# A change to a kernel

A Trainium2 kernel in raw Bass. Each change is traced through the code before it is run; then its result is given, and at the end why.

## The inputs

From the reference program:

~~~python
kernel_name = 'mk_gnn_preln_d1_gnn_r8_ca77dd'
_drawn_inputs = setup_inputs
def setup_inputs(seed: int=0):
    np.random.seed(seed)
    _w = jnp.asarray
    def _rec_inputs():
        import jax
        import jax.numpy as jnp
        _gk = jax.random.key(seed)
        x = -0.000202 + 1 * jax.random.normal(jax.random.fold_in(_gk, 1), (6250, 128), jnp.float32)
        src = jax.random.randint(jax.random.fold_in(_gk, 2), (200000,), 0, 6250, jnp.int32)
        dst = jnp.minimum((6250 * jax.random.uniform(jax.random.fold_in(_gk, 3), (200000,)) ** 2.0).astype(jnp.int32), 49999)
        _o = jnp.argsort(dst, stable=True)
        src = src[_o]
        dst = dst[_o]
        edge_attr_20 = jax.random.uniform(jax.random.fold_in(_gk, 11), (200000, 20), jnp.float32, 0.0, 1)
        edge_weight1 = jax.random.uniform(jax.random.fold_in(_gk, 13), (200000, 1), jnp.float32, 0.0, 1)
        return (x, src, dst, edge_attr_20, edge_weight1)
    x, src, dst, edge_attr_20, edge_weight1 = _rec_inputs()
    def _L0_gnn_setup():
        import jax, jax.numpy as jnp
        import numpy as np
        N_ATOMS = 6250
        N_PAIRS = 200000
        F = 128
        NF = 128
        RBF = 20
        LOG2 = float(np.log(2.0))
        def shifted_softplus(x):
            return jax.nn.softplus(x) - LOG2
        key = jax.random.key(seed)
        ks = jax.random.split(key, 12)
        inv = lambda n: 1.0 / np.sqrt(n)
        return {'atomic_embedding': jax.random.normal(ks[0], (N_ATOMS, F), jnp.float32), 'pair_indices': jax.random.randint(ks[1], (2, N_PAIRS), 0, N_ATOMS, jnp.int32), 'f_ij': jax.random.uniform(ks[2], (N_PAIRS, RBF), jnp.float32), 'f_ij_cutoff': jax.random.uniform(ks[3], (N_PAIRS, 1), jnp.float32), 'W_in': jax.random.normal(ks[4], (F, NF), jnp.float32) * inv(F), 'W_f1': jax.random.normal(ks[5], (RBF, NF), jnp.float32) * inv(RBF), 'b_f1': jnp.zeros((NF,), jnp.float32), 'W_f2': jax.random.normal(ks[6], (NF, NF), jnp.float32) * inv(NF), 'b_f2': jnp.zeros((NF,), jnp.float32), 'W_o1': jax.random.normal(ks[7], (NF, F), jnp.float32) * inv(NF), 'b_o1': jnp.zeros((F,), jnp.float32), 'W_o2': jax.random.normal(ks[8], (F, F), jnp.float32) * inv(F), 'b_o2': jnp.zeros((F,), jnp.float32)}
    _L0_gnn_all = _L0_gnn_setup()
    _L0_gnn_in = {k: v for k, v in _L0_gnn_all.items() if k in ('W_in', 'W_f1', 'b_f1', 'W_f2', 'b_f2', 'W_o1', 'b_o1', 'W_o2', 'b_o2')}
    del _L0_gnn_all
    return {'x': x, 'src': src, 'dst': dst, 'edge_attr_20': edge_attr_20, 'edge_weight1': edge_weight1, 'L0_gnn_W_in': _L0_gnn_in['W_in'], 'L0_gnn_W_f1': _L0_gnn_in['W_f1'], 'L0_gnn_b_f1': _L0_gnn_in['b_f1'], 'L0_gnn_W_f2': _L0_gnn_in['W_f2'], 'L0_gnn_b_f2': _L0_gnn_in['b_f2'], 'L0_gnn_W_o1': _L0_gnn_in['W_o1'], 'L0_gnn_b_o1': _L0_gnn_in['b_o1'], 'L0_gnn_W_o2': _L0_gnn_in['W_o2'], 'L0_gnn_b_o2': _L0_gnn_in['b_o2']}
def setup_inputs(seed=0):
    import zlib
    import numpy as np
    out = dict(_drawn_inputs(seed))
    spreads = {'L0_gnn_b_f1': (0.0, 0.1),
     'L0_gnn_b_f2': (0.0, 0.1),
     'L0_gnn_b_o1': (0.0, 0.1),
     'L0_gnn_b_o2': (0.0, 0.1)}
    factors = {}
    for name, (base, spread) in spreads.items():
        noise = np.random.default_rng([zlib.crc32(name.encode()), seed]).standard_normal(out[name].shape)
        drawn = base * np.exp(spread * noise) if base else spread * noise
        out[name] = jnp.asarray(drawn.astype(out[name].dtype))
    for name, factor in factors.items():
        out[name] = (out[name] * factor).astype(out[name].dtype)
    return out
~~~

## The kernel

This version passes the check below. Parts that the changes do not touch are left out, as marked.

~~~python
from contextlib import ExitStack
import math
import concourse.bass as bass
from concourse import mybir
P = 128
T = 4
# ... lines 7 to 17 stand in the diff
    N, F = x.shape
    E, RBF = edge_attr.shape
    NCH = -(-E // CE)
# ... lines 21 to 23 left out
    G = -(-NCH // P)
    rows_of = [min(P, NCH - g * P) for g in range(G)]
    NB = -(-N // P)
    NLAST = N - (NB - 1) * P
    NQ = -(-NB // 4)
    EB = 3
# ... lines 30 to 33 left out
    NU = NCH // U
    NPE = NU * len(ON_PE)
# ... lines 36 to 42 stand in the diff
    dst_rows = nc.dram_tensor("dst_rows", (NCH, CE), bf16, kind="Internal").ap()
    ctx = ExitStack()
    with ctx:
        def sb(name, shape, dt=fp32):
            return ctx.enter_context(nc.sbuf_tensor(name, shape, dt))
        def sem(name):
            return ctx.enter_context(nc.semaphore(name))
        def high_half(words):
            return words.bitcast(bf16).rearrange("p (n two) -> p n two", two=2)[:, :, 1]
        ident = sb("ident", [P, P])
        ones = sb("ones", [P, P])
        ones_bf = sb("ones_bf", [P, P], bf16)
# ... lines 55 to 61 stand in the diff
        w_in = sb("w_in", [P, F])
        KA = T * RBF
# ... lines 64 to 73 left out
        bf2_mid = sb("bf2_mid", [P, F], bf16)
# ... lines 75 to 81 stand in the diff
        rstd = sb("rstd", [P, NB])
# ... lines 83 to 102 stand in the diff
        dst_rel = region5[:, G * CE // 2:G * CE].bitcast(bf16).rearrange("p (g e) -> p g e", g=G)
        payload = region5[:, 0:2 * T * PC].rearrange("p (h t c) -> p h t c", h=2, t=T)
# ... lines 105 to 108 left out
        region6 = sb("region6", [P, max(ZB * F, 4 * EB * F) + G * 2 * P])
# ... lines 110 to 118 stand in the diff
        spread = sb("spread", [P, G])
        src_col = sb("src_col", [P, G * P, T])
# ... lines 121 to 123 left out
        base_row = sb("base_row", [1, G * P], i32)
# ... lines 125 to 134 stand in the diff
        rank_max = sb("rank_max", [P, 1])
        attr = sb("attr", [P, 4, T * RBF])
        dst_b = sb("dst_b", [P, 4, CE], bf16)
        src_b = sb("src_b", [P, 4, CE], i16)
        xwin = sb("xwin", [P, 4, F])
# ... lines 140 to 152 stand in the diff
        s_chunks = [sem("src_loaded"), sem("dst_loaded"), sem("cutoff_loaded")]
# ... lines 154 to 162 left out
        s_tr = sem("hT_in_psum")
# ... lines 164 to 186 left out
        s_attr = [sem(f"attr_loaded{k}") for k in range(4)]
# ... lines 188 to 192 left out
        s_scat = [sem(f"scattered{t}") for t in range(T)]
        s_aTp = sem("attrT_in_psum")
        s_aT = sem("attrT_ready")
        s_hp = sem("hidden_in_psum")
# ... lines 197 to 199 left out
        s_h = sem("hidden_ready")
# ... lines 201 to 207 stand in the diff
        s_idx = sem("targets_ready")
        s_xgp = sem("xg_in_psum")
        s_xg = sem("xg_ready")
        s_fp = sem("filter_in_psum")
        s_msg = sem("message_ready")
        s_sp = sem("sums_in_psum")
        s_s = sem("sums_ready")
# ... lines 215 to 217 left out
        s_binps = sem("binned_in_psum")
        s_binned = sem("binned_ready")
        s_node = sem("in_node_ready")
        s_dense = sem("node_sums_in_psum")
        s_accT = sem("node_sums_added")
# ... lines 223 to 248 left out
        def known(c):
            return type(c) is int
        def on_pe(u, k):
            return k % U in ON_PE and (not known(u) or 0 <= u * U + k < NU * U)
        def exists(u, k):
            return not known(u) or 0 <= u * U + k < NCH
        def pool_chunk(u, k):
            return exists(u, k) and not on_pe(u, k)
        def pe_until(u, k):
            if known(u):
                return sum(1 for c in range(min(u * U + k + 1, NU * U)) if c % U in ON_PE)
            q, r = divmod(k, U)
            return (u + q) * len(ON_PE) + sum(1 for n in ON_PE if n <= r)
        def pool_until(u, k):
            if known(u):
                return max(0, min(u * U + k + 1, NCH)) - pe_until(u, k)
            q, r = divmod(k, U)
            return (u + q) * (U - len(ON_PE)) + (r + 1 - sum(1 for n in ON_PE if n <= r))
        def wait(eng, semaphore, value):
            if not known(value) or value > 0:
                eng.wait_ge(semaphore, value)
        def after(eng, semaphore, u, k):
            wait(eng, semaphore, u * U + k + 1)
        def after_slot(eng, semaphores, u, k):
            if not known(u) or u * U + k >= 0:
                wait(eng, semaphores[k % 4], (u * (U // 4) + k // 4 + 1) * 16)
        def src_rows_until(u, k):
            if known(u):
                return sum(1 for c in range(k % 4, u * U + k + 1, 4) if c % U not in ON_PE or c >= NU * U)
            q, r = divmod(k, U)
# ... lines 279 to 296 stand in the diff
            for u in range(FIRST_PEELED):
                for k in range(U):
                    step(u, k)
# ... lines 300 to 306 stand in the diff
            for i in range(-2, 6):
                step(i, i % 4)
# ... lines 309 to 315 stand in the diff
        def past(eng, semaphore, c, per=1):
            if not known(c) or c >= 0:
                eng.wait_ge(semaphore, c * per + per)
        def past_slot(eng, semaphores, c, slot, dmas=1):
            if not known(c) or c >= 0:
                eng.wait_ge(semaphores[slot], (c - slot) * (4 * dmas) + 16 * dmas)
# ... lines 322 to 330 left out
        def _(sp):
# ... lines 332 to 388 left out
            def edge_rows(c):
# ... lines 390 to 395 stand in the diff
                    if exists(u, n):
# ... lines 397 to 399 left out
                        sp.dma_start(attr[:, slot, :], edge_rows(c).rearrange("(p t) k -> p (t k)", t=T)).then_inc(s_attr[slot], 16)
                        after(sp, s_oh, u, n - 4)
# ... lines 402 to 408 stand in the diff
                    if exists(u, n):
# ... lines 410 to 412 left out
                        if known(u) and u * U + n == 0:
# ... lines 414 to 419 stand in the diff
                after_parts()
                def step(i, m):
                    c, slot = i + 2, (m + 2) % 4
# ... lines 423 to 429 stand in the diff
                        sp.sem_inc(s_sp_go, 1)
# ... lines 431 to 436 stand in the diff
# ... lines 437 to 445 left out
        def _(pool):
# ... lines 447 to 468 left out
            def scatter(t, slot):
                pool.sem_inc(s_go, 1)
                nc.gpsimd.indirect_dma_start(
                    out=acc[t], out_offset=bass.IndirectOffsetOnAxis(ap=target[:, slot, t:t + 1], axis=0),
                    in_=summed[:, slot, t * F:(t + 1) * F], in_offset=None,
                    compute_op=ALU.add).then_inc(s_scat[t], 16)
            def hybrid_scatters():
                def step(u, k):
                    n = k - 1
                    if pool_chunk(u, n):
                        wait(pool, s_idx, pool_until(u, n))
                        wait(pool, s_s, pool_until(u, n))
                        for t in range(T):
                            wait(pool, s_scat[t], 16 * (pool_until(u, n) - 1))
# ... lines 483 to 522 left out
        def _(act):
# ... lines 524 to 564 left out
            def softplus(z, a, steps, value):
                nc.scalar.activation(a, z, ACT.Abs).then_inc(steps[0], 1)
                act.wait_ge(steps[0], value)
# ... lines 568 to 587 stand in the diff
                        after(act, s_hp, u, n)
# ... lines 589 to 593 left out
                    if exists(u, n):
                        after(act, s_xgp, u, n)
                        after(act, s_msg, u, n - 2)
                        for t in range(T):
# ... lines 598 to 603 stand in the diff
                    if pool_chunk(u, n):
# ... lines 605 to 619 stand in the diff
                        past(act, s_h, c - 2)
                        softplus(hidden_ps, hidden_exp[:, odd, :], (s_size, s_exp, s_log), c + 1)
                    c, slot, odd = i, m, m % 2
                    if there(c):
                        past_slot(act, s_gath, c, slot, T)
                        past(act, s_msg, c - 2)
                        for t in range(T):
# ... lines 627 to 638 stand in the diff
# ... lines 639 to 654 left out
        def _(dve):
            chain = [0]
            def link(ins):
                chain[0] += 1
                ins.then_inc(s_chain, 1)
                dve.wait_ge(s_chain, chain[0])
            V = nc.vector
            V.memset(ones[:, :], 1.0)
            V.memset(attrT[64:96, :, :], 1.0).then_inc(s_ones, 1)
# ... lines 664 to 670 stand in the diff
            link(V.tensor_tensor(row_in_window[:, :], row_in_window[:, :], past_second[:, :], ALU.add))
# ... lines 672 to 674 left out
            V.tensor_scalar(spare_row[:, :], row_no[:, 0:1], float(N), None, ALU.add).then_inc(s_const, 1)
# ... lines 676 to 809 left out
# ... lines 810 to 827 stand in the diff
            def combine(odd):
                V.scalar_tensor_tensor(hidden[:, odd, :], hidden_ps, 0.0, hidden_exp[:, odd, :], ALU.max, ALU.add).then_inc(s_h, 1)
# ... lines 830 to 842 stand in the diff
                        after(dve, s_xgp, u, n - 2)
                        V.tensor_scalar(onehot[0:KW, n % 2, :], dst_b[0:KW, n % 4, :], row_in_window[0:KW, 0:1], None,
                                        ALU.is_equal).then_inc(s_oh, 1)
# ... lines 846 to 851 stand in the diff
                        wait(dve, s_sp, pool_until(u, n - 2))
                        duplicates(u * U + n, n % 4, same[:, n % 2, :])
# ... lines 854 to 878 stand in the diff
                        after(dve, s_msg, u, n)
                        V.tensor_copy(payload[:, h, :, 3 * F:PC], digits[:, bass.ds(kk, 1), :, :].rearrange("p o t d -> p (o t) d"))
                        V.tensor_tensor(middle, whole, top(0), ALU.subtract).then_inc(s_mid, 1)
                        wait(dve, s_mid, kk + 1)
                        V.tensor_tensor(low, middle, top(1), ALU.subtract).then_inc(s_pay, 1)
                    if on_pe(u, k - 2):
# ... lines 885 to 913 stand in the diff
                        past(dve, s_fp, c - 2)
                        combine(odd)
                    c, slot, odd = i, m, m % 2
                    if there(c):
                        past_slot(dve, s_srcb, c, slot)
                        past(dve, s_sp, c - 2)
# ... lines 920 to 936 stand in the diff
            dve.wait_ge(s_res, 1)
            def add_up(q):
                n, h = len(piece(q)) * F, q % 4
                dve.wait_ge(s_ald[h], 16 * T * (q // 4 + 1))
                V.tensor_tensor(acc_sb[:, h, 0, 0:n], acc_sb[:, h, 0, 0:n], acc_sb[:, h, 1, 0:n], ALU.add).then_inc(s_add01, 1)
# ... lines 942 to 979 left out
        def _(pe):
# ... lines 981 to 1047 left out
            for j in range(2 * T):
# ... lines 1049 to 1056 stand in the diff
                ins.then_inc(s_hp, 1)
            def filter_product(odd):
                MM(ps[2], ones_bf[:, :], bf2_parts[:, :, :].rearrange("p t f -> p (t f)"), start=True, stop=False, skip_group_check=True)
                for t in range(T):
                    ins = MM(ps[2][:, t * F:(t + 1) * F], hidden[:, odd, t * P:(t + 1) * P], w_f2[:, :],
                             start=False, stop=(t == T - 1), skip_group_check=True)
# ... lines 1063 to 1108 stand in the diff
                    n = k
                    if exists(u, n):
# ... lines 1111 to 1113 left out
                        for t in range(T):
                            ins = MM(ps[3][:, t * F:(t + 1) * F], onehot[0:KW, n % 2, t * P:(t + 1) * P],
                                     high_half(xwin[0:KW, n % 4, :]), start=True, stop=True)
                        ins.then_inc(s_xgp, 1)
# ... lines 1118 to 1123 stand in the diff
                    if pool_chunk(u, n):
# ... lines 1125 to 1139 stand in the diff
                        past(pe, s_h, c - 1)
                        hidden_product(odd)
                    c, odd = i, m % 2
                    if there(c):
# ... lines 1144 to 1156 stand in the diff
                    n, h = len(piece(q)), q % 2
# ... lines 1158 to 1160 left out
                    for j in range(n):
                        ins = TR(ps[2 + h][:, j * P:(j + 1) * P], total[:, h, j * F:(j + 1) * F], ident[:, :])
                    ins.then_inc(s_tp, 1)
# ... lines 1164 to 1180 left out
def kernel(**inputs):
# ... lines 1182 to 1187 left out
    for name in _INS:
        a = _np.ascontiguousarray(inputs[name])
        arrays[f"in_{name}_dram"] = a
        args.append(nc.dram_tensor(f"in_{name}_dram", a.shape, _mybir.dt.from_np(a.dtype), kind="ExternalInput").ap())
    shape = arrays["in_x_dram"].shape
    args.append(nc.dram_tensor("out_dram", shape, _mybir.dt.float32, kind="ExternalOutput").ap())
# ... lines 1194 to 1196 left out
~~~

## The check

Each version is built for the chip and then run in the instruction-level simulator with its race detector on. The run must end, and the outputs must be finite and agree with the reference within bounds. A version can fail by a data race, a semaphore race, a deadlock, NaN or inf, wrong values, a read of memory that it has not written, or a refusal by the build. The simulator fills memory that was never written with NaN and refuses most reads of bytes that still belong to an earlier tile.

## Change 1, to the kernel above

~~~diff
--- before.py
+++ after.py
@@ -7,11 +7,13 @@
 CE = P * T
 W = 42
 KW = 3 * W
-U = 8
-ON_PE = (3, 7)
+U = 16
+ON_PE = (3, 7, 11, 15)
 BINS = 16
 CAP = 64
-FIRST_PEELED = 3
+FIRST_PEELED = 2
+SLOTS = 4
+FW = P + 1
 def gnn_kernel(nc, x, src, dst, edge_attr, cutoff, W_in, W_f1, b_f1, W_f2, b_f2, W_o1, b_o1, W_o2, b_o2, out):
     fp32, bf16, fp16, i32, i16 = (mybir.dt.float32, mybir.dt.bfloat16, mybir.dt.float16, mybir.dt.int32, mybir.dt.int16)
     ALU, ACT, AX = mybir.AluOpType, mybir.ActivationFunctionType, mybir.AxisListType
@@ -36,7 +38,8 @@
     NL = NB * P // BINS
     JT = BINS * CAP // P
     PC = 3 * F + 2
-    assert NU >= FIRST_PEELED + 2 and NL <= 512 and NPE % 8 == 0
+    NQU = len(ON_PE)
+    assert NU >= FIRST_PEELED + 2 and NL <= 512 and NPE % 4 == 0 and NQU % SLOTS == 0 and JT == 2 * SLOTS and F == P
     acc = [nc.dram_tensor(f"acc{t}", (ACC_ROWS, F), fp32, kind="Internal").ap() for t in range(T)]
     xw_parts = nc.dram_tensor("xw_parts", (3, N, F), fp32, kind="Internal").ap()
     src_rows = nc.dram_tensor("src_rows", (NCH, CE), i16, kind="Internal").ap()
@@ -55,7 +58,9 @@
         column_no = sb("column_no", [P, P])
         row_no = sb("row_no", [P, 1])
         is_row = sb("is_row", [P, 3])
-        earlier = sb("earlier", [P, P])
+        weight = sb("weight", [P, 1])
+        weight_limit = sb("weight_limit", [P, 1])
+        weight_bits = sb("weight_bits", [P, 1], i32)
         later_bf = sb("later_bf", [P, P], bf16)
         counting = sb("counting", [P, BINS * CAP], fp16)
         spare_row = sb("spare_row", [P, 1])
@@ -75,7 +80,6 @@
         bf2_rest = sb("bf2_rest", [P, F])
         bf2_sum = sb("bf2_sum", [P, F])
         bf2_parts = sb("bf2_parts", [P, T, F], bf16)
-        xs = sb("xs", [P, NB, F])
         stats = sb("stats", [P, NB, 6])
         meanvar = sb("meanvar", [P, NB, 2])
         std = sb("std", [P, NB])
@@ -83,20 +87,25 @@
         region1 = sb("region1", [P, max(3 * G * CE, BINS * NL)])
         chunk_f = region1[:, 0:3 * G * CE].rearrange("p (k g e) -> p k g e", k=3, g=G)
         accT = region1[:, 0:BINS * NL].rearrange("p (b l) -> p b l", b=BINS)
-        region2 = sb("region2", [P, max(NB * F, 4 * T * EB * F, 14 * CE)])
+        pe_src, local_i, bit_i = (region1[:, k * NPE * T:(k + 1) * NPE * T].bitcast(i32).rearrange("p (n t) -> p n t", t=T) for k in range(3))
+        bin_f = region1[:, 3 * NPE * T:4 * NPE * T].rearrange("p (n t) -> p n t", t=T)
+        assert 4 * NPE * T <= G * CE
+        region2 = sb("region2", [P, max(NB * F, 4 * T * EB * F, 14 * CE + 2 * T)])
         normed = region2[:, 0:NB * F].rearrange("p (b f) -> p b f", f=F)
-        hidden_exp, hidden, xg, message, same = (
-            region2[:, k * 2 * CE:(k + 1) * 2 * CE].rearrange("p (h e) -> p h e", h=2) for k in range(5))
-        summed = region2[:, 10 * CE:14 * CE].rearrange("p (s e) -> p s e", s=4)
+        hidden_exp, hidden, xg, same = (
+            region2[:, k * 2 * CE:(k + 1) * 2 * CE].rearrange("p (h e) -> p h e", h=2) for k in range(4))
+        message = region2[:, 14 * CE - 6 * CE:14 * CE - 4 * CE + 2 * T].rearrange("p (h t c) -> p h t c", h=2, t=T)
+        summed = region2[:, 10 * CE + 2 * T:14 * CE + 2 * T].rearrange("p (s e) -> p s e", s=4)
         acc_sb = region2[:, 0:4 * T * EB * F].rearrange("p (h t n) -> p h t n", h=4, t=T)
         region3 = sb("region3", [P, max(2 * G * CE, T * BINS * CAP, T * NPE * BINS // 2)])
         chunk_i = region3[:, 0:2 * G * CE].bitcast(i32).rearrange("p (k g e) -> p k g e", k=2, g=G)
         in_bin = region3[:, 0:T * NPE * BINS // 2].bitcast(bf16).rearrange("p (t n b) -> p t n b", t=T, b=BINS)
         place = region3[:, 0:T * BINS * CAP].bitcast(bf16).rearrange("p (h t n) -> p h t n", h=2, t=T)
         hid_o = region3[:, 0:2 * EB * F].rearrange("p (h n) -> p h n", h=2)
-        region4 = sb("region4", [P, max(2 * 4 * 3 * F, JT * PC, 4 * T * F)])
-        parts = region4[:, 0:2 * 4 * 3 * F].rearrange("p (h k b f) -> p h k b f", h=2, k=3, b=4)
-        binned = region4[:, 0:JT * PC].bitcast(bf16).rearrange("p (h j c) -> p h j c", h=2, j=JT)
+        parts = sb("parts", [P, 2, 3, 4, F])
+        region4 = sb("region4", [P, max(NB * F, SLOTS * JT * PC // 2, 4 * T * F)])
+        xs = region4[:, 0:NB * F].rearrange("p (b f) -> p b f", f=F)
+        binned = region4[:, 0:SLOTS * JT * PC // 2].bitcast(bf16).rearrange("p (h j c) -> p h j c", h=SLOTS, j=JT)
         gathered = region4[:, 0:4 * T * F].rearrange("p (s t f) -> p s t f", s=4, t=T)
         region5 = sb("region5", [P, max(G * CE, 2 * T * PC, 2 * EB * F)])
         src_16 = region5[:, 0:G * CE // 2].bitcast(i16).rearrange("p (g e) -> p g e", g=G)
@@ -110,9 +119,9 @@
         zeros = region6[:, 0:ZB * F]
         diag = region6[:, max(ZB * F, 4 * EB * F):].rearrange("p (g k n) -> p g k n", g=G, k=2)
         total, totalT = (region6[:, k * 2 * EB * F:(k + 1) * 2 * EB * F].rearrange("p (h n) -> p h n", h=2) for k in range(2))
-        region7 = sb("region7", [P, max(2 * 4 * P, 2 * NL, 2 * EB * F)])
+        region7 = sb("region7", [P, max(2 * 4 * P, SLOTS * NL, 2 * EB * F)])
         hT = region7[:, 0:2 * 4 * P].rearrange("p (h n) -> p h n", h=2)
-        in_node = region7[:, 0:2 * NL].bitcast(bf16).rearrange("p (h r l) -> p h r l", h=2, r=2)
+        in_node = region7[:, 0:SLOTS * NL].bitcast(bf16).rearrange("p (q h l) -> p q h l", q=2, h=SLOTS)
         log_o = region7[:, 0:2 * EB * F].rearrange("p (h n) -> p h n", h=2)
         dst_min = sb("dst_min", [P, G])
         dst_max = sb("dst_max", [P, G])
@@ -125,10 +134,6 @@
         widest = sb("widest", [1, 2])
         narrow = sb("narrow", [1, 1])
         in_order = sb("in_order", [1, 1], i32)
-        pe_src = sb("pe_src", [P, NPE, T], i32)
-        local_i = sb("local_i", [P, NPE, T], i32)
-        bit_i = sb("bit_i", [P, NPE, T], i32)
-        bin_f = sb("bin_f", [P, NPE, T])
         digits = sb("digits", [P, NPE, T, 2])
         rank = sb("rank", [P, T, NPE])
         place_col = sb("place_col", [P, NPE, T])
@@ -140,13 +145,12 @@
         dst_now = sb("dst_now", [P, 4, T], i32)
         attrT = sb("attrT", [96, 2, P])
         onehot = sb("onehot", [P, 2, CE], bf16)
-        same_earlier = sb("same_earlier", [P, CE], bf16)
-        n_earlier = sb("n_earlier", [P, 4, T])
         moved = sb("moved", [P, 4, T])
         target = sb("target", [P, 4, T], i32)
         ps_all = ctx.enter_context(nc.psum_tensor("ps", [P, 8, 512], fp32))
         ps = [ps_all[:, i, :] for i in range(8)]
         attrT_ps, hidden_ps = ps[0], ps[1]
+        sums_ps = ps_all[:, 0:8, :].rearrange("p (k four) c -> p k four c", k=2)[:, :, 0, P:P + 2 * FW].rearrange("p k (t c) -> p k t c", c=FW)
         binned_ps = ps[5]
         s_xs = [sem(f"x_loaded{k}") for k in range(4)]
         s_w = sem("weights_loaded")
@@ -201,7 +205,8 @@
         s_ones = sem("attrT_ones_ready")
         s_oh = sem("onehot_ready")
         s_same = sem("same_ready")
-        s_first = sem("n_earlier_ready")
+        s_wcol = sem("message_weights_ready")
+        s_last = sem("last_x_reloaded")
         s_go = sem("pool_may_go")
         s_sp_go = sem("sync_may_go")
         s_moved = sem("moved_ready")
@@ -279,18 +284,35 @@
             ours = [n for n in range(k % 4, U, 4) if n not in ON_PE]
             return (u + q) * len(ours) + sum(1 for n in ours if n <= r)
         BINNED_AT = {4: (0,), 5: (1, 2), 6: (3, 4), 7: (5, 6), 8: (7,)}
+        NODES_AT = ((5, 0, (3, 2)), (6, 0, (1, 0)), (7, 1, (3, 2)), (8, 1, (1, 0)))
+        DENSE_AT = ((7, 0), (9, 1))
+        ADDED_AT = ((8, 0), (10, 1))
+        LAST_DENSE = NU * U - U + ON_PE[-1] + DENSE_AT[-1][0]
+        EXTRA = 2 * (SLOTS - 1)
+        def tile_of(kk_slot, i):
+            return (2 * kk_slot + i) % JT
         def binnings(u, k):
             jobs = []
             for off in sorted(BINNED_AT, reverse=True):
                 if (k - off) % U in ON_PE and on_pe(u, k - off):
-                    jobs += [(u, k - off, j) for j in BINNED_AT[off]]
+                    jobs += [(pe_until(u, k - off) - 1, ON_PE.index((k - off) % U) % SLOTS, i) for i in BINNED_AT[off]]
             return jobs
-        def dense_job(u, k):
-            j = (k - 4) % U
-            v = (k - 4 - j) // U - 1
-            if j >= JT or known(u) and not 0 <= u + v < NU:
-                return None
-            return u + v, j
+        def dense_jobs(u, k, table, lag):
+            jobs = []
+            for off, i, *more in sorted(table, reverse=True):
+                if (k - off) % U in ON_PE and on_pe(u, k - off):
+                    jobs.append((pe_until(u, k - off) - 1, ON_PE.index((k - off) % U) % SLOTS, i, *more))
+            if known(u):
+                e = u * U + k - LAST_DENSE - 1 - lag
+                if 0 <= e < EXTRA:
+                    jobs.append((NPE + e // 2, e // 2, e % 2, *[(3, 2, 1, 0) for _ in table[0][2:]]))
+            return jobs
+        def holds(kk, d):
+            return not known(kk) or 0 <= kk - d < NPE
+        def nodes_until(kk, i):
+            if known(kk):
+                return sum(sum(1 for d in range(SLOTS) if holds(q, d)) * (2 if q < kk else i + 1) for q in range(kk + 1))
+            return kk * (2 * SLOTS) + SLOTS * (i + 1) - SLOTS * (SLOTS - 1)
         def hybrid_steps(eng, step):
             for k in (-2, -1):
                 step(0, k)
@@ -300,7 +322,7 @@
             with eng.Fori(0, NU - FIRST_PEELED - 1) as turn:
                 for k in range(U):
                     step(turn + FIRST_PEELED, k)
-            for c in range((NU - 1) * U, max(NCH + 1, NU * U + 4 + JT)):
+            for c in range((NU - 1) * U, max(NCH + 2, LAST_DENSE + EXTRA + 3)):
                 step(c // U, c % U)
         def general_steps(eng, step):
             turns = (NCH - 2 - 6) // 4
@@ -309,7 +331,7 @@
             with eng.Fori(0, turns) as turn:
                 for j in range(4):
                     step(turn * 4 + (6 + j), (6 + j) % 4)
-            for i in range(6 + turns * 4, NCH + 1):
+            for i in range(6 + turns * 4, NCH + 2):
                 step(i, i % 4)
         def there(c):
             return not known(c) or 0 <= c < NCH
@@ -390,6 +412,11 @@
                 if known(c) and c == NCH - 1:
                     return edge_attr[TAIL:E, :]
                 return edge_attr[bass.ds(c * CE, CE), :]
+            def reload_nodes():
+                whole = NB if NLAST == P else NB - 1
+                sp.dma_start(xs[:, 0:whole, :], x[0:whole * P, :].rearrange("(b p) f -> p b f", p=P)).then_inc(s_last, 16)
+                if NLAST < P:
+                    sp.dma_start(xs[0:NLAST, NB - 1, :], x[(NB - 1) * P:N, :]).then_inc(s_last, 16)
             def hybrid_loads():
                 def step(u, k):
                     n, slot = k + 2, (k + 2) % 4
@@ -402,7 +429,7 @@
                         sp.sem_inc(s_sp_go, 1)
                         sp.dma_start(dst_b[:, slot, :], dst_rows[bass.ds(c, 1), :].to_broadcast([P, CE])).then_inc(s_dstb[slot], 16)
                     if pool_chunk(u, n):
-                        wait(sp, s_first, pool_until(u, n - 4))
+                        wait(sp, s_same, pool_until(u, n - 4))
                         sp.sem_inc(s_sp_go, 1)
                         sp.dma_start(src_b[:, slot, :], src_rows[bass.ds(u * U + n, 1), :].to_broadcast([P, CE])).then_inc(s_srcb[slot], 16)
                     n, slot = k + 1, (k + 1) % 4
@@ -414,6 +441,8 @@
                             after_parts()
                         sp.dma_start(xwin[0:KW, slot, :], xw_parts[:, bass.ds(base, W), :]).then_inc(s_xwin[slot], 16)
                 hybrid_steps(sp, step)
+                sp.wait_ge(s_dense, 2 * NPE + EXTRA)
+                reload_nodes()
                 for t in range(T):
                     sp.wait_ge(s_scat[t], 16 * pool_until(NU, NCH))
             def general_loads():
@@ -423,7 +452,7 @@
                     if there(c):
                         past(sp, s_aTp, c - 4)
                         sp.dma_start(attr[:, slot, :], edge_rows(c).rearrange("(p t) k -> p (t k)", t=T)).then_inc(s_attr[slot], 16)
-                        past(sp, s_first, c - 4)
+                        past(sp, s_same, c - 4)
                         sp.sem_inc(s_sp_go, 1)
                         sp.dma_start(src_b[:, slot, :], src_rows[bass.ds(c, 1), :].to_broadcast([P, CE])).then_inc(s_srcb[slot], 16)
                         past_slot(sp, s_gath, c - 4, slot, T)
@@ -431,6 +460,8 @@
                         ends = dst[TAIL:E] if known(c) and c == NCH - 1 else dst[bass.ds(c * CE, CE)]
                         sp.dma_start(dst_now[:, slot, :], ends.rearrange("(p t) -> p t", t=T)).then_inc(s_dnow[slot], 16)
                 general_steps(sp, step)
+                sp.wait_ge(s_xg, NCH)
+                reload_nodes()
                 for t in range(T):
                     sp.wait_ge(s_scat[t], 16 * NCH)
             sp.wait_ge(s_base, 1)
@@ -568,20 +599,15 @@
                 nc.scalar.activation(a, a, ACT.Exp, scale=-1.0).then_inc(steps[1], 1)
                 act.wait_ge(steps[1], value)
                 nc.scalar.activation(a, a, ACT.Ln, bias=1.0).then_inc(steps[2], 1)
-            def take_binned(u, n, j):
-                kk = pe_until(u, n) - 1
-                h = ON_PE.index(n % U)
-                q = n // U
-                wait(act, s_binps, kk * JT + j + 1)
-                wait(act, s_dense, (u + q - 1) * JT + j + 1)
+            def take_binned(kk, h, i):
+                j = tile_of(h, i)
+                wait(act, s_binps, kk * JT + i + 1)
+                before = (h - 1 - j // 2) % SLOTS + 1
+                if holds(kk, SLOTS):
+                    wait(act, s_dense, (kk - before) * 2 + j % 2 + 1)
                 nc.scalar.activation(binned[:, h, j, :], binned_ps[:, 0:PC], ACT.Copy).then_inc(s_binned, 1)
             def hybrid_evacuations():
                 def step(u, k):
-                    n = k + 2
-                    if exists(u, n):
-                        after(act, s_aTp, u, n)
-                        after(act, s_hp, u, n - 2)
-                        nc.scalar.activation(attrT[0:KA, n % 2, :], attrT_ps[0:KA, n % 2 * P:n % 2 * P + P], ACT.Copy).then_inc(s_aT, 1)
                     jobs = binnings(u, k)
                     n = k + 1
                     if exists(u, n):
@@ -598,6 +624,11 @@
                             last = nc.scalar.activation(xg[:, n % 2, t * F:(t + 1) * F], ps[3][:, t * F:(t + 1) * F], ACT.Copy,
                                                         scale=cut_col[:, bass.ds(u * U + n, 1), t])
                         last.then_inc(s_xg, 1)
+                    n = k + 2
+                    if exists(u, n):
+                        after(act, s_aTp, u, n)
+                        after(act, s_hp, u, n - 2)
+                        nc.scalar.activation(attrT[0:KA, n % 2, :], attrT_ps[0:KA, 0:P], ACT.Copy).then_inc(s_aT, 1)
                     for job in jobs[1:]:
                         take_binned(*job)
                     n = k - 1
@@ -605,15 +636,10 @@
                         wait(act, s_sp, pool_until(u, n))
                         for t in range(T):
                             wait(act, s_scat[t], 16 * pool_until(u, n - 4))
-                        nc.scalar.activation(summed[:, n % 4, :], ps[4][:, :], ACT.Copy).then_inc(s_s, 1)
+                        nc.scalar.activation(summed[:, n % 4, :].rearrange("p (k t f) -> p k t f", k=2, t=2), sums_ps[:, :, :, 0:F], ACT.Copy).then_inc(s_s, 1)
                 hybrid_steps(act, step)
             def general_evacuations():
                 def step(i, m):
-                    c = i + 2
-                    if there(c):
-                        past(act, s_aTp, c)
-                        past(act, s_hp, c - 2)
-                        nc.scalar.activation(attrT[0:KA, m % 2, :], attrT_ps[0:KA, m % 2 * P:m % 2 * P + P], ACT.Copy).then_inc(s_aT, 1)
                     c, odd = i + 1, (m + 1) % 2
                     if there(c):
                         past(act, s_hp, c)
@@ -627,12 +653,17 @@
                             last = nc.scalar.activation(xg[:, odd, t * F:(t + 1) * F], gathered[:, slot, t, :], ACT.Copy,
                                                         scale=cut_col[:, bass.ds(c, 1), t])
                         last.then_inc(s_xg, 1)
+                    c = i + 2
+                    if there(c):
+                        past(act, s_aTp, c)
+                        past(act, s_hp, c - 2)
+                        nc.scalar.activation(attrT[0:KA, m % 2, :], attrT_ps[0:KA, 0:P], ACT.Copy).then_inc(s_aT, 1)
                     c, slot = i - 1, (m - 1) % 4
                     if there(c):
                         past(act, s_sp, c)
                         for t in range(T):
                             past(act, s_scat[t], c - 4, 16)
-                        nc.scalar.activation(summed[:, slot, :], ps[4][:, :], ACT.Copy).then_inc(s_s, 1)
+                        nc.scalar.activation(summed[:, slot, :].rearrange("p (k t f) -> p k t f", k=2, t=2), sums_ps[:, :, :, 0:F], ACT.Copy).then_inc(s_s, 1)
                 general_steps(act, step)
             act.wait_ge(s_ones, 1)
             if REPEATED:
@@ -664,7 +695,9 @@
             V.memset(ones_bf[:, :], 1.0)
             dve.wait_ge(s_iota, 3)
             V.tensor_scalar(ident[:, :], column_no[:, :], row_no[:, 0:1], None, ALU.is_equal)
-            V.tensor_scalar(earlier[:, :], column_no[:, :], row_no[:, 0:1], None, ALU.is_lt)
+            link(V.tensor_scalar(weight_bits[:, :], row_no[:, 0:1], -1.0, 127.0 + 63.0, ALU.mult, ALU.add))
+            link(V.tensor_scalar(weight[:, :].bitcast(i32), weight_bits[:, :], 23, None, ALU.logical_shift_left))
+            V.tensor_scalar(weight_limit[:, :], weight[:, :], 2.5, None, ALU.mult)
             V.tensor_scalar(later_bf[:, :], column_no[:, :], row_no[:, 0:1], None, ALU.is_gt)
             V.tensor_scalar(row_in_window[:, :], row_no[:, 0:1], float(W), -float(W), ALU.is_ge, ALU.mult)
             link(V.tensor_scalar(past_second[:, :], row_no[:, 0:1], float(2 * W), -float(W), ALU.is_ge, ALU.mult))
@@ -810,18 +843,17 @@
             dve.wait_ge(s_col, 2 * G)
             if REPEATED:
                 V.memset(cut_col[0:REPEATED // T, NCH - 1, :], 0.0).then_inc(s_cut, 1)
+            dve.wait_ge(s_tr, NQ)
+            V.tensor_copy(message[:, :, :, F:FW].rearrange("p h t o -> p (h t) o"),
+                          weight[:, 0:1].unsqueeze(1).to_broadcast([P, 2 * T, 1])).then_inc(s_wcol, 1)
             def duplicates(c, slot, same_half):
                 V.tensor_tensor(same_half.rearrange("p (t e) -> p t e", t=T),
                                 src_b[:, slot, :].rearrange("p (t e) -> p t e", t=T),
                                 src_col[:, bass.ds(c, 1), :].rearrange("p o t -> p (o t)").unsqueeze(2).to_broadcast([P, T, P]),
                                 ALU.is_equal).then_inc(s_same, 1)
-                for t in range(T):
-                    last = V.scalar_tensor_tensor(same_earlier[:, t * P:(t + 1) * P], src_b[:, slot, t * P:(t + 1) * P],
-                                                  src_col[:, bass.ds(c, 1), t], earlier[:, :],
-                                                  ALU.is_equal, ALU.mult, accum_out=n_earlier[:, slot, t:t + 1])
-                last.then_inc(s_first, 1)
             def move(slot):
-                V.tensor_scalar(moved[:, slot, :], n_earlier[:, slot, :], 0.0, spare_row[:, 0:1], ALU.is_gt, ALU.mult).then_inc(s_moved, 1)
+                V.tensor_scalar(moved[:, slot, :].rearrange("p (k t) -> p k t", k=2), sums_ps[:, :, :, F], weight_limit[:, 0:1],
+                                spare_row[:, 0:1], ALU.is_gt, ALU.mult).then_inc(s_moved, 1)
             def aim(c, slot):
                 V.tensor_tensor(target[:, slot, :], moved[:, slot, :], src_col[:, bass.ds(c, 1), :].rearrange("p o t -> p (o t)"),
                                 ALU.max).then_inc(s_idx, 1)
@@ -830,13 +862,21 @@
             def hybrid_work():
                 def places(u, n, tiles):
                     kk = pe_until(u, n) - 1
-                    h = ON_PE.index(n % U)
+                    h = ON_PE.index(n % U) % 2
                     if tiles[0] == 0:
                         wait(dve, s_binps, (kk - 1) * JT)
                     for t in tiles:
                         V.tensor_scalar(place[:, h, t, :], counting[:, :], place_col[:, bass.ds(kk, 1), t], None,
                                         ALU.is_equal).then_inc(s_place, 1)
                 def step(u, k):
+                    n = k - 2
+                    if pool_chunk(u, n):
+                        wait(dve, s_sp, pool_until(u, n))
+                        move(n % 4)
+                        wait(dve, s_moved, pool_until(u, n))
+                        for t in range(T):
+                            wait(dve, s_scat[t], 16 * pool_until(u, n - 4))
+                        aim(u * U + n, n % 4)
                     n = k + 1
                     if exists(u, n):
                         after_slot(dve, s_dstb, u, n)
@@ -846,6 +886,15 @@
                         after(dve, s_log, u, n)
                         after(dve, s_fp, u, n - 1 - 1)
                         combine(n % 2)
+                    for kk, h, i in dense_jobs(u, k, ADDED_AT, 1):
+                        j = tile_of(h, i)
+                        wait(dve, s_dense, kk * 2 + i + 1)
+                        into = accT[:, 2 * j:2 * j + 2, :]
+                        if known(kk) and kk < SLOTS:
+                            V.tensor_copy(into, ps_all[:, 6:8, 0:NL]).then_inc(s_accT, 1)
+                        else:
+                            wait(dve, s_accT, (kk - SLOTS) * 2 + i + 1)
+                            V.tensor_tensor(into, into, ps_all[:, 6:8, 0:NL], ALU.add).then_inc(s_accT, 1)
                     n = k
                     if pool_chunk(u, n):
                         wait(dve, s_srcb[n % 4], 16 * src_rows_until(u, n))
@@ -854,25 +903,19 @@
                     if exists(u, n):
                         after(dve, s_fp, u, n)
                         after(dve, s_xg, u, n)
+                        filtered = ps[2].rearrange("p (t f) -> p t f", t=T)
+                        gate = xg[:, n % 2, :].rearrange("p (t f) -> p t f", t=T)
                         if on_pe(u, n):
                             kk = pe_until(u, n) - 1
                             wait(dve, s_binps, (kk - 1) * JT)
-                            V.tensor_tensor(payload[:, ON_PE.index(n % U), :, 0:F], ps[2].rearrange("p (t f) -> p t f", t=T),
-                                            xg[:, n % 2, :].rearrange("p (t f) -> p t f", t=T), ALU.mult).then_inc(s_msg, 1)
+                            V.tensor_tensor(payload[:, ON_PE.index(n % U) % 2, :, 0:F], filtered, gate, ALU.mult).then_inc(s_msg, 1)
                             places(u, n, (0, 1))
                         else:
-                            V.tensor_tensor(message[:, n % 2, :], ps[2], xg[:, n % 2, :], ALU.mult).then_inc(s_msg, 1)
-                    if pool_chunk(u, n):
-                        wait(dve, s_first, pool_until(u, n))
-                        move(n % 4)
-                        wait(dve, s_moved, pool_until(u, n))
-                        for t in range(T):
-                            wait(dve, s_scat[t], 16 * pool_until(u, n - 4))
-                        aim(u * U + n, n % 4)
+                            V.tensor_tensor(message[:, n % 2, :, 0:F], filtered, gate, ALU.mult).then_inc(s_msg, 1)
                     n = k - 1
                     if on_pe(u, n):
                         kk = pe_until(u, n) - 1
-                        h = ON_PE.index(n % U)
+                        h = ON_PE.index(n % U) % 2
                         whole, middle, low = (payload[:, h, :, i * F:(i + 1) * F] for i in range(3))
                         def top(i):
                             return payload_high[:, h, :, i * F:(i + 1) * F]
@@ -885,29 +928,29 @@
                         places(u, k - 2, (2,))
                     if on_pe(u, k - 3):
                         places(u, k - 3, (3,))
-                    job = dense_job(u, k)
-                    if job:
-                        v, j = job
-                        wait(dve, s_dense, v * JT + j + 1)
-                        into = accT[:, 2 * j:2 * j + 2, :]
-                        if known(v) and v == 0:
-                            V.tensor_copy(into, ps_all[:, 6:8, 0:NL]).then_inc(s_accT, 1)
-                        else:
-                            V.tensor_tensor(into, into, ps_all[:, 6:8, 0:NL], ALU.add).then_inc(s_accT, 1)
-                    job = dense_job(u, k + 1)
-                    if job:
-                        v, j = job
-                        wait(dve, s_dense, v * JT + j - 1)
-                        for r in range(len(ON_PE)):
-                            wait(dve, s_binned, (v * len(ON_PE) + r) * JT + j + 1)
-                            V.tensor_scalar(in_node[:, j % 2, r, :], counting[:, 0:NL], binned[:, r, j, 3 * F:3 * F + 1],
-                                            binned[:, r, j, 3 * F + 1:PC], ALU.subtract, ALU.is_equal).then_inc(s_node, 1)
+                    for kk, h, i, ages in dense_jobs(u, k, NODES_AT, 0):
+                        j = tile_of(h, i)
+                        wait(dve, s_dense, kk * 2 + i - 1)
+                        for d in ages:
+                            if holds(kk, d):
+                                slot = (h - d) % SLOTS
+                                wait(dve, s_binned, (kk - d) * JT + i + 2 * d + 1)
+                                V.tensor_scalar(in_node[:, i, slot, :], counting[:, 0:NL], binned[:, slot, j, 3 * F:3 * F + 1],
+                                                binned[:, slot, j, 3 * F + 1:PC], ALU.subtract, ALU.is_equal).then_inc(s_node, 1)
                 hybrid_steps(dve, step)
-                dve.wait_ge(s_accT, NU * JT)
+                dve.wait_ge(s_accT, 2 * NPE + EXTRA)
             def general_work():
                 V.memset(accT, 0.0).then_inc(s_accz_T, 1)
                 dve.wait_ge(s_accz_T, 1)
                 def step(i, m):
+                    c, slot = i - 2, (m - 2) % 4
+                    if there(c):
+                        past(dve, s_sp, c)
+                        move(slot)
+                        past(dve, s_moved, c)
+                        for t in range(T):
+                            past(dve, s_scat[t], c - 4, 16)
+                        aim(c, slot)
                     c, odd = i + 1, (m + 1) % 2
                     if there(c):
                         past(dve, s_log, c)
@@ -920,17 +963,13 @@
                         duplicates(c, slot, same[:, odd, :])
                         past(dve, s_fp, c)
                         past(dve, s_xg, c)
-                        V.tensor_tensor(message[:, odd, :], ps[2], xg[:, odd, :], ALU.mult).then_inc(s_msg, 1)
-                        past(dve, s_first, c)
-                        move(slot)
-                        past(dve, s_moved, c)
-                        for t in range(T):
-                            past(dve, s_scat[t], c - 4, 16)
-                        aim(c, slot)
+                        V.tensor_tensor(message[:, odd, :, 0:F], ps[2].rearrange("p (t f) -> p t f", t=T),
+                                        xg[:, odd, :].rearrange("p (t f) -> p t f", t=T), ALU.mult).then_inc(s_msg, 1)
                 general_steps(dve, step)
             payload_high = payload.rearrange("p h t c -> p (h t c)").bitcast(bf16).rearrange(
                 "p (h t c two) -> p h t c two", h=2, t=T, two=2)[:, :, :, :, 1]
             both(dve, lambda: dve.value_load(in_order[0:1, 0:1], min_val=0, max_val=1), hybrid_work, general_work)
+            dve.wait_ge(s_last, 32 if NLAST < P else 16)
             V.tensor_tensor(xs[:, 0:NB - 1, :], xs[:, 0:NB - 1, :],
                             bo2_row[:, :].unsqueeze(1).to_broadcast([P, NB - 1, F]), ALU.add)
             V.tensor_tensor(xs[0:NLAST, NB - 1, :], xs[0:NLAST, NB - 1, :], bo2_row[0:NLAST, :], ALU.add).then_inc(s_res, 1)
@@ -1049,8 +1088,8 @@
                 ranks(j)
             pe.wait_ge(s_rmax, 1)
             TR(ps[7][0:1, 0:P], rank_max[:, 0:1], ident[:, :]).then_inc(s_rmps, 1)
-            def transposed_attr(slot, odd):
-                TR(attrT_ps[0:KA, odd * P:odd * P + P], attr[:, slot, :], ident[:, :]).then_inc(s_aTp, 1)
+            def transposed_attr(slot):
+                TR(attrT_ps[0:KA, 0:P], attr[:, slot, :], ident[:, :]).then_inc(s_aTp, 1)
             def hidden_product(odd):
                 for t in range(T):
                     ins = MM(hidden_ps[:, t * P:(t + 1) * P], w_f1[:, t, :], attrT[0:KA + 1, odd, :], start=True, stop=True)
@@ -1063,46 +1102,40 @@
                 ins.then_inc(s_fp, 1)
             def same_product(odd):
                 for t in range(T):
-                    ins = MM(ps[4][:, t * F:(t + 1) * F], same[:, odd, t * P:(t + 1) * P], message[:, odd, t * F:(t + 1) * F],
-                             start=True, stop=True)
+                    ins = MM(sums_ps[:, t // 2, t % 2, :], same[:, odd, t * P:(t + 1) * P], message[:, odd, t, :], start=True, stop=True)
                 ins.then_inc(s_sp, 1)
             payload_high = payload.rearrange("p h t c -> p (h t c)").bitcast(bf16).rearrange(
                 "p (h t c two) -> p h t c two", h=2, t=T, two=2)[:, :, :, :, 1]
-            def bin_up(u, n, j):
-                kk = pe_until(u, n) - 1
-                h = ON_PE.index(n % U)
-                if j == 0:
+            def bin_up(kk, h, i):
+                j = tile_of(h, i)
+                if i == 0:
                     wait(pe, s_pay, kk + 1)
                     wait(pe, s_place, T * (kk + 1))
-                wait(pe, s_binned, kk * JT + j)
+                wait(pe, s_binned, kk * JT + i)
                 for t in range(T):
-                    ins = MM(binned_ps[:, 0:PC], place[:, h, t, j * P:(j + 1) * P], payload_high[:, h, t, :],
+                    ins = MM(binned_ps[:, 0:PC], place[:, h % 2, t, j * P:(j + 1) * P], payload_high[:, h % 2, t, :],
                              start=(t == 0), stop=(t == T - 1))
                 ins.then_inc(s_binps, 1)
+            def add_nodes(kk, h, i):
+                j = tile_of(h, i)
+                wait(pe, s_node, nodes_until(kk, i))
+                wait(pe, s_accT, kk * 2 + i)
+                ages = [d for d in (3, 2, 1, 0) if holds(kk, d)]
+                for d in ages:
+                    slot = (h - d) % SLOTS
+                    for part in range(3):
+                        for r in range(2):
+                            rows = slice(r * CAP, (r + 1) * CAP)
+                            ins = MM(ps[6 + r][:, 0:NL], binned[rows, slot, j, part * F:(part + 1) * F], in_node[rows, i, slot, :],
+                                     start=(d == ages[0] and part == 0), stop=(d == ages[-1] and part == 2))
+                ins.then_inc(s_dense, 1)
             def hybrid_products():
                 def step(u, k):
-                    n = k + 2
-                    if exists(u, n):
-                        after_slot(pe, s_attr, u, n)
-                        after(pe, s_aT, u, n - 1)
-                        transposed_attr(n % 4, n % 2)
                     n = k + 1
                     if exists(u, n):
                         after(pe, s_aT, u, n)
                         after(pe, s_h, u, n - 1)
                         hidden_product(n % 2)
-                    job = dense_job(u, k)
-                    if job:
-                        v, j = job
-                        wait(pe, s_node, (v * JT + j + 1) * len(ON_PE))
-                        wait(pe, s_accT, v * JT + j)
-                        for h in range(len(ON_PE)):
-                            for i in range(3):
-                                for r in range(2):
-                                    rows = slice(r * CAP, (r + 1) * CAP)
-                                    ins = MM(ps[6 + r][:, 0:NL], binned[rows, h, j, i * F:(i + 1) * F], in_node[rows, j % 2, h, :],
-                                             start=(h == 0 and i == 0), stop=(h == len(ON_PE) - 1 and i == 2))
-                        ins.then_inc(s_dense, 1)
                     jobs = binnings(u, k)
                     for job in jobs[:1]:
                         bin_up(*job)
@@ -1118,6 +1151,15 @@
                         after(pe, s_h, u, n)
                         after(pe, s_msg, u, n - 1)
                         filter_product(n % 2)
+                    n = k + 2
+                    if exists(u, n):
+                        after_slot(pe, s_attr, u, n)
+                        after(pe, s_aT, u, n - 1)
+                        wait(pe, s_s, pool_until(u, n - 4))
+                        wait(pe, s_moved, pool_until(u, n - 4))
+                        transposed_attr(n % 4)
+                    for job in dense_jobs(u, k, DENSE_AT, 0):
+                        add_nodes(*job)
                     for job in jobs[1:]:
                         bin_up(*job)
                     n = k - 1
@@ -1125,15 +1167,13 @@
                         wait(pe, s_same, pool_until(u, n))
                         after(pe, s_msg, u, n)
                         wait(pe, s_s, pool_until(u, n) - 1)
+                        wait(pe, s_moved, pool_until(u, n) - 1)
+                        if exists(u, n + 3):
+                            after(pe, s_aT, u, n + 3)
                         same_product(n % 2)
                 hybrid_steps(pe, step)
             def general_products():
                 def step(i, m):
-                    c, slot, odd = i + 2, (m + 2) % 4, m % 2
-                    if there(c):
-                        past_slot(pe, s_attr, c, slot)
-                        past(pe, s_aT, c - 1)
-                        transposed_attr(slot, odd)
                     c, odd = i + 1, (m + 1) % 2
                     if there(c):
                         past(pe, s_aT, c)
@@ -1144,13 +1184,24 @@
                         past(pe, s_h, c)
                         past(pe, s_msg, c - 1)
                         filter_product(odd)
+                    c, slot = i + 2, (m + 2) % 4
+                    if there(c):
+                        past_slot(pe, s_attr, c, slot)
+                        past(pe, s_aT, c - 1)
+                        past(pe, s_s, c - 4)
+                        past(pe, s_moved, c - 4)
+                        transposed_attr(slot)
                     c, odd = i - 1, (m - 1) % 2
                     if there(c):
                         past(pe, s_same, c)
                         past(pe, s_msg, c)
                         past(pe, s_s, c - 1)
+                        past(pe, s_moved, c - 1)
+                        if there(c + 3):
+                            past(pe, s_aT, c + 3)
                         same_product(odd)
                 general_steps(pe, step)
+            pe.wait_ge(s_wcol, 1)
             both(pe, lambda: pe.value_load(in_order[0:1, 0:1], min_val=0, max_val=1), hybrid_products, general_products)
             for q in range(NPC + 2):
                 if q < NPC:
~~~

### Trace

1. The diff in order.
   - Constants: `U = 16`, four `ON_PE` chunks per turn, `FIRST_PEELED = 2`, `SLOTS = 4`, `FW = 129`; new asserts.
   - SBUF: `earlier`, `same_earlier`, `n_earlier` removed; `weight`, `weight_limit`, `weight_bits` added; `xs` moves into region4, `pe_src`, `local_i`, `bit_i`, `bin_f` into region1; `parts` gets its own tensor; `message` gains a column per t; `binned` and `in_node` get 4 slots.
   - PSUM: `sums_ps` takes columns 128..385 of banks 0 and 4; `attrT_ps` uses columns 0..127 of bank 0 only.
   - Semaphores: `s_first` removed; `s_wcol`, `s_last` added.
   - Helpers: `dense_jobs`, `holds`, `nodes_until`, `tile_of`; longer tails.
   - SP: `s_same` guards `src_b`; `reload_nodes`. ACT: `attrT` copy later, new `take_binned`, `summed` from `sums_ps`. DVE: weights, `move`/`aim` two steps late, new node and add schedule. PE: later transposes, `add_nodes`, new waits.

2. Sizes. NCH = 391, NU = 24, NPE = 96, NB = 49, NL = 392, JT = 8, PC = 386. The asserts hold: 96 % 4 = 0, 4 % 4 = 0, 8 = 2·4, 4·96·4 = 1536 ≤ 2048. The PE chunks are those with c % 4 = 3 below 384, the same set as before. In words, additions are region2 8, region4 3184, `parts` 3072, region7 544, weights 3; removals are 6272 + 128 + 1536 + 272. SBUF use shrinks.

3. Region2 bounds. `same` ends at 4096, `message` is 4096..5127 (1032 = 2·4·129), and `summed` is 5128..7175. No overlap. The constant column lands on old `normed` bytes; `dve.wait_ge(s_tr, NQ)` stands before the write, and PE takes `s_wcol` before either path. Later message writes cover only `0:F`, so the column survives.

4. Weight arithmetic. Row p gets exponent bits 190 − p, so 2^(63−p), normal for p = 0..127. Both producing steps are linked. For row e without an earlier duplicate the sum is at most 2·w(e); with one it is at least 3·w(e). The limit 2.5·w(e) separates them, rounding included. This reproduces `n_earlier > 0`, since the old mask was column < row.

5. Does bank 0 see a PE write during an ACT or DVE read? At step k, `transposed_attr` for k+2 waits `s_s` and `s_moved` through chunk k−2, the last sums issued. `same_product` for k−1 then waits `s_aT` for k+2. At 388, chunk 391 does not exist, but `hidden_product` for 390 in that same step already waited for the last `s_aT`. PE writes are ordered with every reader of banks 0 and 4.

6. Do those waits form a cycle? `s_aT` for k+2 comes from ACT step k, ahead of `summed` for k−1. `s_moved` for k−2 opens DVE step k and needs only `s_sp` from PE step k−1. ACT's `xg` precedes the moved `attrT` copy, while PE issues the xg and filter products before the transpose. At k = −2 only transpose 0 and its copy run; k = −1 runs hidden 0. The orders agree.

7. ACT's `summed` copy and DVE's `move` both wait on `s_sp`, and both read banks 0 and 4. DVE step k−1 waits on nothing that ACT issues after `summed` for k−2, so the two reads are unordered. The Trainium skill (PSUM — Partial Sum Buffer) counts ACT read against DVE read in a bank and quadrant as a collision on silicon. The bytes are only read, so no value ordering is missing; whether this check reports two reads is not settled by the printed lines. This stays as the main risk.

8. Dense schedule. Chunk kk in slot h bins tiles (2h+i) % 8. Dense kk consumes pair 2h, 2h+1 from slots h−d, whose binning index is i+2d, matching `(kk - d) * JT + i + 2 * d + 1`. Every chunk finishes at kk+3. For kk = 0..3 tiles 0..7 are covered once by `tensor_copy`, and all those jobs are in known turns.

9. Reuse of `binned`. `before` lies in 1..4 and names the last dense job on pair j//2. For h = 0, i = 0 it is 4; for i = 7, j = 7 it is 1, needing dense (kk−1, 1), issued at n+5, while the take is at n+8. Closed.

10. Node counts. Known kk from 3 to 95: 2(1+2+3) + 8(kk−3) + 4(i+1) = 8kk − 12 + 4(i+1), equal to the symbolic branch. `in_node[i]` reuse waits 2kk+i−1, exactly dense (kk−1, i). Dense at n+7 needs accT through (kk−1, 1), added at DVE n+6; dense at n+9 needs the add at n+8.

11. Tail. LAST_DENSE = 368 + 15 + 9 = 392, EXTRA = 6. Nodes and dense run at c = 393..398, adds at 394..399, and the range ends at 400. DVE step 393 adds (95, 1) before making nodes for 96; PE's accT wait of 192 is met. Final counts are 192 + 6 = 198 for `s_dense` and `s_accT`, as waited. For kk = 98 only d = 3 holds, and start and stop both fall on it.

12. Payload and place use h % 2. Chunk n+8 waits `(kk - 1) * JT`, meaning its predecessor by two is fully binned; PE issues that last binning as `jobs[:1]`, before the filter product DVE needs. No cycle.

13. Other reuse. `duplicates` waits `s_sp` for k−2, protecting `same` and the following `message` write. `src_b` is now read only by the compare that posts `s_same`. `target` waits on the scatters four chunks back. `general_steps` reaches i = 392, so chunk 390 is moved and aimed.

14. `xs` reload. It starts after `s_dense` 198, when every `binned` reader is done. Two DMAs add 32 and DVE waits 32, since NLAST = 106. `pe_src` and its neighbours share `chunk_f` block 0; their writers are in omitted lines, so no fault is shown there. Later `accT` writes are DVE's own, behind its wait on `s_flag`, and adds to one tile wait on `s_accT`.

15. Operand check. The four matmul outputs are 129 fp32 columns inside one bank, ending at 386. `moved` and `sums_ps[..., F]` are both [P, 2, 2]. The ACT and DVE PSUM reads are fp32. No refusal follows.

16. Weighing. No count, slot or byte range fails. The riskiest new access is the shared write bank 0, closed by the waits `after(pe, s_aT, u, n + 3)` and `s_s`/`s_moved`. The unordered ACT and DVE reads remain the one doubt. A pass is forecast.

Verdict before the run: it passes the check (chance of passing: 73 in 100).

### Result

The version failed with a data race.

~~~text
PsumBankConflict: PSUM bank conflict (core 0): Activation READ(ps) and the earlier DVE READ(ps) both use PSUM bank 0, partitions 0-31, and nothing orders them: the earlier instruction is DVE instruction #292 and engine Activation is only synchronized with DVE instructions through #287.
Prior Instruction I-7988 : DVE TensorScalarPtr wait:S[sums_in_psum]>=1 out=[dt.float32@moved_set:[[16, 128], [1, 4]]] in=[dt.float32@ps_set+256:[[4096, 128], [2048, 2], [129, 2]], dt.float32@weight_limit_set:[[1, 128], [1, 1]], dt.float32@spare_row_set:[[1, 128], [1, 1]]] op0=AluOpType.is_gt reverse0=False op1=AluOpType.mult reverse1=False apply_transpose=False is_tensor_scalar_addr=False is_scalar_tensor_tensor=False is_tensor_tensor_scan=False negate_second_output=False  update:S[moved_ready]++1
Current Instruction I-4592 : ACT Activation wait:S[sums_in_psum]>=1 out=[dt.float32@region2_set+5128:[[7176, 128], [1, 512]]] in=[dt.float32@ps_set+128:[[4096, 128], [2048, 2], [129, 2], [1, 128]], 0, 1, 0] func=ActivationFunctionType.Copy  update:S[sums_ready]++1
~~~

## Trying a fix

Step 7 found this: Activation I-4592, the `summed` copy, and DVE I-7988 (#292), `move`, both wait only for `sums_in_psum` 1 and read bank 0. A repair must order them; `move` waiting on `s_s` does so in both paths, before PE reuses the banks.

~~~diff
--- before.py
+++ after.py
@@ -873,4 +873,5 @@
                     if pool_chunk(u, n):
                         wait(dve, s_sp, pool_until(u, n))
+                        wait(dve, s_s, pool_until(u, n))
                         move(n % 4)
                         wait(dve, s_moved, pool_until(u, n))
@@ -947,4 +948,5 @@
                     if there(c):
                         past(dve, s_sp, c)
+                        past(dve, s_s, c)
                         move(slot)
                         past(dve, s_moved, c)
~~~

Each `move` now follows the ACT copy of the same chunk, and the next sums already wait for `s_moved`. No cycle shows: `summed` for n ends ACT step n+1, whose visible needs come from DVE steps up to n+1, while `move` opens DVE step n+2. `s_s` rises only on ACT, once per sum. The `attrT` copies are already ordered against `move` through PE. A hidden fault in the untried dense schedule or tail remains possible. Chance of passing: 82 in 100.

The patched version passed the check.

The run confirms that ordering the two PSUM readers was the only thing the check still asked for; the patched version was not run on a chip. The patch cures the fault and keeps the whole change. It gives up the overlap of the `summed` copy with `move`. The kept `s_sp` waits before `move` are now implied by `s_s`. The two hunks stand in two paths of which a run takes only one, so the pass does not prove the hunk in the other path.

## Why change 1 failed

The deciding rule comes from the Trainium skill (PSUM — Partial Sum Buffer), and the check agrees: a ScalarE read overlapping a VectorE read in one bank and quadrant raises `PSUM_COLLISION` and mostly returns wrong data, even on different columns. Before the change the `ps[4]` copy was the only reader of the sums, and `move` took `n_earlier` from SBUF. On a chip the error and the wrong data would come when the two reads overlap in time. Not run on a chip.

The trace in hindsight. Step 7 found the exact pair and showed it unordered, then discounted it: "The bytes are only read, so no value ordering is missing". The page it cites says that colliding readers mostly get wrong data, and that read against read raises the error. Two reads with no order between them were therefore a fault, and the check reported the PSUM bank conflict as a data race. Step 16 repeated the error by calling this "the one doubt" and naming the PE write to bank 0 the riskiest access.

Recounted, the space sums of step 2, the `before` range of step 9, the node counts of step 10 and the tail of step 11 hold. Step 5, which speaks of PE writes, holds too. The patched version passed with all of these lines as they were, so no second fault was hidden behind the first in this check.

To carry over. When a change adds an access to PSUM, list every engine that reads or writes that bank and quadrant. Two accesses from different engines need an order between them, two reads included, even on different columns.
